# A change to a kernel

A Trainium2 kernel in raw Bass. Each change is traced through the code before it is run; then its result is given, and at the end why.

## The inputs

The reference program's inputs, by name, type and shape:

~~~text
x: float32 [6250, 128]
src: int32 [100000]
dst: int32 [100000]
edge_attr_128: float32 [100000, 128]
L0_gnn_W1: float32 [256, 128]
L0_gnn_b1: float32 [128]
L0_gnn_W2: float32 [128, 128]
L0_gnn_b2: float32 [128]
L0_gnn_W3: float32 [128, 128]
L0_gnn_b3: float32 [128]
L0_gnn_ln_w: float32 [128]
L0_gnn_ln_b: float32 [128]
L1_gnn_Wq: float32 [2, 128, 128]
L1_gnn_bq: float32 [2, 128]
L1_gnn_Wk: float32 [2, 128, 128]
L1_gnn_bk: float32 [2, 128]
L1_gnn_Wv: float32 [2, 128, 128]
L1_gnn_bv: float32 [2, 128]
L1_gnn_Wo: float32 [2, 128, 128]
L1_gnn_bo: float32 [2, 128]
L1_gnn_Wpos: float32 [2, 128, 128]
L1_gnn_bpos: float32 [2, 128]
L1_gnn_Wdeg: float32 [2, 1, 128]
L1_gnn_bdeg: float32 [2, 128]
L1_gnn_ln1_g: float32 [2, 128]
L1_gnn_ln1_b: float32 [2, 128]
L1_gnn_ln2_g: float32 [2, 128]
L1_gnn_ln2_b: float32 [2, 128]
L1_gnn_W1: float32 [2, 128, 512]
L1_gnn_b1: float32 [2, 512]
L1_gnn_W2: float32 [2, 512, 128]
L1_gnn_b2: float32 [2, 128]
~~~

## The kernel

This version passes the check below. Parts that the changes do not touch are left out, as marked.

~~~python
from contextlib import ExitStack
import concourse.bass as bass
from concourse import mybir
ALU = mybir.AluOpType
ACT = mybir.ActivationFunctionType
AX_X = mybir.AxisListType.X
F32 = mybir.dt.float32
BF16 = mybir.dt.bfloat16
I32 = mybir.dt.int32
ENGINE = mybir.EngineType
P = 128
N, E, D = 6250, 100000, 128
HEADS, HD, LAYERS, FF = 8, 16, 2, 512
MW = D + HEADS
# ... lines 15 to 26 left out
QUAD, QUADS = 4, 16
BODY = QUAD * QUADS
# ... lines 29 to 31 left out
AT_QUADS = AT_BODIES * QUADS
# ... lines 33 to 37 left out
GROUP = 4
# ... lines 39 to 48 left out
DVE_SLOTS = ((0, 1), (1,))
# ... lines 50 to 65 left out
SPAN = QUADS // 2
ARENA = (2 * KV_SLOTS * D + (SEL_SLOTS * QUAD + QUAD + SELT_SLOTS * QUAD) * P + 2 * QUAD * D + 2 * QUAD * (MW + 3 * HEADS)
         + UNIT * (4 * D + 2 * P + FF + 3 * D))
LAG = 3
UPDATE_SLOT = 1
# ... lines 71 to 85 left out
class Table:
    def __init__(self, no, name, edges, tiles, steps, src):
        self.no, self.name, self.edges, self.tiles = no, name, edges, tiles
        self.chunks = -(-tiles // P)
        self.step_chunks = -(-steps // P)
        self.rows, self.steps = self.chunks * P, self.step_chunks * P
        self.last_start = E - edges
        self.repeated = tiles * edges - E
        self.src = src
        self.width = edges * (2 if src else 1) + 1
def gnn_kernel(nc, A, out):
# ... lines 97 to 101 left out
    with ctx:
# ... lines 103 to 119 left out
        agg = sb("aggregate", [P, NT, MW])
        iota_n = sb("iota_n", [P, P])
        ident = sb("ident", [P, P])
# ... lines 123 to 149 left out
        bank = ctx.enter_context(nc.psum_tensor("bank", [P, 8, 512], F32))
        class Area:
            def __init__(self, *regions):
                self.regions, self.used = regions, [0] * len(regions)
# ... lines 154 to 169 left out
        src_lo, src_hi = [area.take(HIST_PAD // 2)[0:HIST_ROWS, :].bitcast(BF16) for _ in range(2)]
# ... lines 171 to 194 left out
        place_i = [area.take(AT.step_chunks, 1).bitcast(I32) for _ in range(3)]
        place_f = [area.take(AT.step_chunks, 1) for _ in range(4)]
# ... lines 197 to 200 left out
        per_unit = [area.take(DUOS, 1) for _ in range(12)]
        family = [area.take(FAMILIES * DUOS, 1) for _ in range(3)]
        grid = [area.take(max(DUOS * DUOS, AT.step_chunks * FAMILIES * DUOS), 1) for _ in range(2)]
# ... lines 204 to 214 left out
        raw_qkv = [area.take(3 * D, 1) for _ in range(LAYERS)]
        raw_pos = [area.take(D, 1) for _ in range(LAYERS)]
        pos_t = [area.take(D, 1) for _ in range(LAYERS)]
        raw_a = [area.take(3 * D, 1) for _ in range(LAYERS)]
        bqkv_row = [area.take(3 * D, 1)[0:1, :] for _ in range(LAYERS)]
        cols_l = [area.take(7 + FF // P, 1) for _ in range(LAYERS)]
        bc_l = [area.take(3 * P, 1).rearrange("p (i n) -> p i n", i=3) for _ in range(LAYERS)]
# ... lines 222 to 229 left out
        msg = area.take(2 * QUAD * MW).rearrange("p (k j c) -> p k j c", k=2, j=QUAD)
# ... lines 231 to 385 left out
        def pool_prepare(pool):
# ... lines 387 to 393 left out
            pool.memset(ident[:, :], 1.0)
# ... lines 395 to 400 left out
            pool.affine_select(out=ident[:, :], in_=ident[:, :], pattern=[[1, P]], compare_op=ALU.is_equal, fill=0.0, base=0,
# ... lines 402 to 427 left out
        def dve_prepare(dve):
# ... lines 429 to 436 left out
            dve.tensor_copy(iota_n[:, :], iota_i[:, 0:P])
# ... lines 438 to 529 left out
        def dve_count_steps(dve):
# ... lines 531 to 536 left out
            odd_tiles = iota_n[:, 0:FULL * DUO].rearrange("p (u t) -> p u t", t=DUO)[:, :, 1:2]
            dve.tensor_tensor(second, AT.step_id, AT.off, ALU.is_gt)
            link(dve, dve.tensor_tensor(lower, AT.ftile.unsqueeze(1).to_broadcast([P, n, k]),
                                        iota_n[:, 1:NT].unsqueeze(2).to_broadcast([P, n, k]), ALU.is_lt))
# ... lines 541 to 548 left out
        def dve_order_steps(dve, part):
            first, mid, steps, count, key, rank, begin, gone, special, offset, some, double = per_unit
            lo, hi, value = (f.rearrange("p (f u) -> p f u", u=DUOS) for f in family)
            units = iota_n[:, 0:DUOS]
            f, m, c, g, x, o, e, d = (t[:, 0:FULL] for t in (first, mid, steps, gone, special, offset, some, double))
# ... lines 554 to 558 left out
            if part == 0:
                dve.wait_ge(s_ahead, 1)
                both = bank[:, AHEAD_BANK, 0:NT - 1].rearrange("p (u t) -> p u t", t=DUO)
                dve.memset(first[:, 0:1], 0.0)
# ... lines 563 to 569 left out
                link(dve, dve.tensor_copy(first[:, 1:DUOS], both[:, :, 1]))
                dve.scalar_tensor_tensor(out=x, in0=f, scalar=1.0, in1=m, op0=ALU.add, op1=ALU.max)
                link(dve, dve.tensor_tensor(c, first[:, 1:DUOS], f, ALU.subtract))
# ... lines 573 to 576 left out
            if part == 1:
# ... lines 578 to 583 left out
                link(dve, dve.tensor_tensor(value[:, 0, :], first, lo[:, 0, :], ALU.subtract))
# ... lines 585 to 616 left out
        def dve_weights(dve, n):
            if n == 0:
                dve.wait_ge(s_wl, 16 * WL_LOADS)
                for l in range(LAYERS):
                    c = cols_l[l]
                    dve.tensor_tensor(raw_pos[l], raw_pos[l], ident[:, :], ALU.add)
# ... lines 623 to 701 left out
        def pe_prepare(pe):
            def columns_to_row(b, columns):
                for k in range(ES.step_chunks):
                    last = pe.transpose(bank[0:1, b, k * P:(k + 1) * P], columns[:, k:k + 1], ident[:, :])
# ... lines 706 to 713 left out
            for k in range(ES.step_chunks):
                for j in range(ES_SUB):
                    last = pe.transpose(bank[:, 6 + k, j * P:(j + 1) * P],
                                        ES.rel[:, k, :].rearrange("s (p j) -> s p j", j=ES_SUB)[:, :, j], ident[:, :])
            last.then_inc(s_relt, 1)
        def pe_weights(pe, n):
            for l in range(LAYERS):
                b = bank[:, W_BANK + l, :]
                pe.wait_ge(s_wprep, 1 + 2 * n + l)
                if n == 0:
                    pe.transpose(b[:, 0:P], raw_pos[l], ident[:, :])
# ... lines 725 to 734 left out
        def pe_attention_table(pe, n):
            def rows(b, source, chunks):
                for i, k in enumerate(chunks):
                    last = pe.transpose(bank[:, b + i // 4, i % 4 * P:(i % 4 + 1) * P], source[:, k, :], ident[:, :])
# ... lines 739 to 756 left out
        def sp_edge_sums(sp):
            sp.wait_ge(s_start_in, 1)
            def body(i, first, last):
                _, starts = nc.values_load_multi_w_load_instructions(
                    es_start[0:1, bass.ds(i * 2 * ES_SLOTS, 2 * ES_SLOTS)], engines=(ENGINE.SP,), min_val=0, max_val=E - ES_EDGES,
                    skip_runtime_bounds_check_because=CLAMPED)
                for n in range(ES_SLOTS if last else 2 * ES_SLOTS):
                    if not first:
# ... lines 765 to 773 left out
        def run_rounds(eng, body, between=None):
            body(0, True, False)
            stops = (1,) + (STOPS if between else ()) + (ES_BODIES - 1,)
            for n, (lo, hi) in enumerate(zip(stops, stops[1:])):
                if n:
                    between(lo)
                with eng.Fori(lo, hi) as i:
                    body(i, False, False)
            body(ES_BODIES - 1, False, True)
        def act_edge_sums(act):
            act.wait_ge(s_tab, 1)
            def build(m, h, first):
                before = m * ACT_SLOTS
                for n in range(ACT_SLOTS):
                    if not first:
                        act.wait_ge(es_sel_act, before + n + 1 - ACT_SLOTS)
                    for j in range(ES_SUB):
                        last = act.activation(es_dist[:, n, j, :], iota_n[:, :], ACT.Abs, scale=-1.0,
# ... lines 792 to 799 left out
            def body(i, first, last):
                for h in range(1 if last else 2):
                    build(i * 2 + h, h, first and h == 0)
            run_rounds(act, body)
        def pool_edge_sums(pool):
            pool.wait_ge(s_tab, 1)
            def body(i):
# ... lines 807 to 809 left out
                for j in range(ES_SUB):
                    one = pool.tensor_scalar(es_sel[:, 1, s, j, :], iota_n[:, :], es_dst[:, m * ES_SLOTS + s, j:j + 1], None, ALU.is_equal)
# ... lines 812 to 836 left out
        def pe_edge_sums(pe):
            def body(i, first, last_body):
                for h in range(2):
                    m = i * 2 + h
                    for s in range(0 if last_body and h == 1 else ES_SLOTS):
# ... lines 842 to 848 left out
                        if not (first and h == 0):
# ... lines 850 to 855 left out
                    for c in range(HIST_ROUND):
                        last = pe.matmul(bank[:, 0, 0:NT], oh_lo[h][:, :, c], oh_hi[h][:, c, :], start=first and h == 0 and c == 0,
# ... lines 858 to 871 left out
        def dve_edge_sums(dve):
# ... lines 873 to 881 left out
            def select(m, h, s):
                if not (isinstance(m, int) and m < 2):
                    dve.wait_ge(es_summed, (m - 2) * ES_SLOTS + s + 1)
                dve.tensor_tensor(es_sel[:, h, s, :, :], iota_n[:, :].unsqueeze(1).to_broadcast([P, ES_SUB, P]),
                                  es_dst[:, bass.ds(m * ES_SLOTS + s, 1), :].rearrange("p s j -> p (s j)").unsqueeze(2)
                                  .to_broadcast([P, ES_SUB, P]), ALU.is_equal).then_inc(es_sel_dve, 1)
            def body(i, first, last):
                _, tiles = nc.values_load_multi_w_load_instructions(
                    es_nt[0:1, bass.ds(i * 2 * ES_SLOTS, 2 * ES_SLOTS)], engines=(ENGINE.DVE,), min_val=0, max_val=NT - 1,
                    skip_runtime_bounds_check_because=CLAMPED)
                def add(m, h, s):
                    dve.wait_ge(es_summed, m * ES_SLOTS + s + 1)
                    if not (first and h == 0 and s == 0):
# ... lines 895 to 897 left out
                for h in range(1 if last else 2):
                    m = i * 2 + h
                    if not (first and h == 0):
# ... lines 901 to 905 left out
                    ahead = () if last else DVE_SLOTS[1 - h]
                    for s in range(2, ES_SLOTS):
                        if s - 2 < len(ahead):
                            select(m + 1, 1 - h, ahead[s - 2])
# ... lines 910 to 967 left out
        def steps_of(who, t):
            return {
                "pe": ("zt", "h1", "h2", "o", "xt") + each("qkv", t),
# ... lines 971 to 979 left out
        class Unit:
            def __init__(self, n, i=0):
                self.b, self.t = n % BUFS, unit_tiles(n) if isinstance(i, int) else UNIT
                self.before = n // BUFS + i
                self.base = (n + i * BUFS) * UNIT
                self.again = n >= BUFS
                self.cols = self.t * P
# ... lines 987 to 999 left out
        def run_units(eng, step, between=None):
            wide = 4 + (eng is nc.sync)
# ... lines 1002 to 1004 left out
            for n in range(BUFS):
                step(*at(n))
                if between is not None:
                    between(eng, n)
            with eng.Fori(0, rounds) as i:
# ... lines 1010 to 1013 left out
        def dense_done(eng):
            for b in range(BUFS):
                units = range(b, UNITS, BUFS)
                for who in ("pe", "act", "dve", "pool"):
                    eng.wait_ge(step_sem[who, b], sum(len(steps_of(who, unit_tiles(n))) for n in units))
                for name, n in TRANSFERS.items():
                    eng.wait_ge(move_sem[name, b], 16 * n * len(units))
# ... lines 1021 to 1023 left out
        def sp_dense(sp):
# ... lines 1025 to 1035 left out
            def step(a, _, __, d, e):
# ... lines 1037 to 1049 left out
        def pool_dense(pool):
            def rstd(u, k):
                neg_mean, var_eps, factor, shift = stat_rows(u)
                pool.wait_ge(*done("dve", f"var{k}", u))
                pool.tensor_tensor(factor, var_eps, half_neg[:, 0:u.t], ALU.pow).then_inc(unit_sem("pool", u), 1)
                pool.wait_ge(*done("pool", f"rstd{k}", u))
                pool.tensor_tensor(shift, factor, neg_mean, ALU.mult).then_inc(unit_sem("pool", u), 1)
            def add_row(u, o, a, row):
                pool.tensor_tensor(o[u.b][:, 0:u.t, :], a[u.b][:, 0:u.t, :], row.to_broadcast([P, u.t, D]), ALU.add
                                   ).then_inc(unit_sem("pool", u), 1)
            def mlp_step(a, c, d, e):
                if d:
                    pool.wait_ge(*done("pool", "zw", d))
                    pool.tensor_tensor(xo[d.b][:, 0:d.t, :], z[d.b][:, 0:d.t, :], xb[d.b][:, 0:d.t, :], ALU.add
                                       ).then_inc(unit_sem("pool", d), 1)
                if a:
                    rstd(a, 0)
                if d:
                    rstd(d, 2)
                if c:
                    pool.wait_ge(*done("act", "z0", c))
                    add_row(c, xb, xb, rows_0[:, 2:3, :])
                    rstd(c, 1)
                if d:
                    rstd(d, 3)
                if c:
                    pool.wait_ge(*done("act", "z1", c))
# ... lines 1077 to 1083 stand in the diff
                last.then_inc(unit_sem("pe", u), 1)
            def product(u, side, w, cols, start=True, stop=True):
                return pe.matmul(bank[:, 2 * u.b + side, 0:u.cols], w, cols, start=start, stop=stop)
            def node_product(u, side, act_rows, w):
                for t in range(u.t):
                    last = pe.matmul(bank[:, 2 * u.b + side, t * P:(t + 1) * P], act_rows[u.b][:, t * P:(t + 1) * P], w,
                                     start=True, stop=True)
                last.then_inc(unit_sem("pe", u), 1)
            def project(u, tiles):
                for t in tiles:
                    if t >= u.t:
                        continue
                    if t >= 2:
                        pe.wait_ge(*done("dve", f"qkv{t - 2}", u))
                    o = bank[:, 2 * u.b + t % 2, 0:3 * D]
                    pe.matmul(o, t_sb[u.b][:, t * P:(t + 1) * P], w_qkv[0][:, :], start=True, stop=False)
                    pe.matmul(o, ones_3[:, :], bias_rows[0][:, :], start=False, stop=True).then_inc(unit_sem("pe", u), 1)
            def free(u):
                if u.again:
                    pe.wait_ge(*done("dve", "self", u, 1))
            def mlp_step(a, c, d, e):
                if c:
# ... lines 1106 to 1116 stand in the diff
                    pe.wait_ge(*done("act", "h2_sb", c))
                    node_product(c, 0, h2_t, w3_0[:, :])
                if e:
                    pe.wait_ge(*done("act", "xt_sb", e))
# ... lines 1121 to 1126 stand in the diff
                    project(e, (2, 3))
            return mlp_step
        def act_dense(act):
            def move(u, side, dest, func=ACT.Copy, **kw):
                act.activation(dest[:, 0:u.cols], bank[:, 2 * u.b + side, 0:u.cols], func, **kw).then_inc(unit_sem("act", u), 1)
            def normalise(u, k, rows, dest, func=ACT.Identity):
                _, _, factor, shift = stat_rows(u)
                act.wait_ge(*done("pool", f"shift{k}", u))
                for t in range(u.t):
                    last = act.activation(dest[u.b][:, t, :], rows[u.b][:, t, :], func, bias=shift[:, t:t + 1], scale=factor[:, t:t + 1])
                last.then_inc(unit_sem("act", u), 1)
            def exp(u):
                act.wait_ge(*done("dve", "att", u))
                act.activation(u.nodes(agg, D, MW), att_s[u.b][:, 2, 0:u.t * HEADS].rearrange("p (t h) -> p t h", h=HEADS),
                               ACT.Exp).then_inc(unit_sem("act", u), 1)
            def free(u):
                if u.again:
                    for name in TRANSFERS:
                        if name != "loaded":
                            act.wait_ge(*moved(name, u, 1))
            def mlp_step(a, c, d, e):
                if c:
                    act.wait_ge(*done("pe", "h2", c))
                    move(c, 1, h2_t[c.b], ACT.Relu, bias=cols_0[:, 1:2])
                if e:
                    act.wait_ge(*done("pe", "xt", e))
# ... lines 1153 to 1158 left out
                if a:
                    act.wait_ge(*done("pe", "zt", a))
# ... lines 1161 to 1171 left out
        def dve_dense(dve):
            def count(u, ins):
                ins.then_inc(unit_sem("dve", u), 1)
            def stats(u, k, rows):
                neg_mean, var_eps, _, _ = stat_rows(u)
# ... lines 1177 to 1209 left out
            def loop_messages(u):
                rows = qkv[u.b][:, 0:u.t, :]
                dve.wait_ge(*done("act", "exp", u))
                count(u, dve.tensor_tensor(u.nodes(agg).rearrange("p t (h c) -> p t h c", h=HEADS),
                                           rows[:, :, 2 * D:3 * D].rearrange("p t (h c) -> p t h c", h=HEADS),
                                           u.nodes(agg, D, MW).unsqueeze(3).to_broadcast([P, u.t, HEADS, HD]), ALU.mult))
# ... lines 1216 to 1237 left out
        def scale_steps(k):
            return (f"bn{k}", f"mean{k}", f"var{k}", f"seed{k}") + tuple(
                f"{what}{k}_{n}" for n in range(NEWTON) for what in ("square", "ratio", "root")) + (f"shift{k}",)
        def update_steps(who, t, part):
            return {
                "pe": (("aggt", "o", "zt") + each("up", UPS) + ("down",), ("xt",) + each("qkv", t)),
# ... lines 1244 to 1246 left out
        SLOT = {"sums": UPDATE_SLOT, "x1": 2,
                "aggt": 2, "aggt_sb": 2, "o": 3, "x": 3, "stats0": 5, "z0": 6,
                "zt": 7, "zt_sb": 7, "up": 8, "up_sb": 8,
                "down": 9, "y": 9, "keep": 10, "stats1": 10, "z1": 11,
                "xt": 12, "xt_sb": 12, "qkv": 13, "qkv_add": 14,
                "logits": 14, "exp": 14, "messages": 15, "send": 15}
        GAPS, PE_GAPS = 9, 2
        GAP = {"guard": (SLOT["sums"], 8), "inverse": (SLOT["sums"] + 1, 0), "an": (SLOT["sums"] + 1, 1),
               "stats0": (SLOT["x"] + 1, 8), "stats1": (SLOT["y"] + 1, 4),
# ... lines 1256 to 1263 left out
        update_sem = {(who, part, b): sem(f"{who}_{('update', 'project')[part]}{b}") for who in WHO for part in PARTS for b in SETS}
        update_move = {(name, b): sem(f"update_{name}{b}") for name in UPDATE_TRANSFERS for b in SETS}
        class Updated:
            def __init__(self, l, j, base, b=0):
                self.l, self.j, self.base, self.b = l, j, base, b
                self.t = UPDATE_TILES[b]
                self.cols = self.t * P
                self.again = not (isinstance(j, int) and j == 0)
                self.more = l + 1 < LAYERS
            def __getitem__(self, name):
                return upd[self.b][name]
            def bank(self, side):
                return bank[:, UPDATE_BANKS[self.b][side], 0:self.cols]
# ... lines 1277 to 1279 left out
                return buf[:, bass.ds(self.base, self.t), lo:hi]
            def degree(self):
                return deg[:, bass.ds(self.base, self.t)]
            def rows(self, d):
                if self.t == 1:
                    return d[(NT - 1) * P:min(d.shape[0], NPAD), :].rearrange("(t p) c -> p t c", t=1)
                return d[0:FULL * DUO * P, :].rearrange("(t p) c -> p t c", p=P)[:, bass.ds(self.base, DUO), :]
            def atts(self, i):
                return att_s[self.b][:, i, 0:self.t * HEADS]
            def stats(self, k):
                b = BUFS - 1 if k == 1 and self.b == 0 else self.b
                rows = norm_stat[b][:, :, :].rearrange("p i t -> p (i t)")
                mean_var = rows[:, 0:2 * self.t].rearrange("p (t w) -> p t w", w=2)
                return mean_var, [rows[:, i * UNIT:i * UNIT + self.t] for i in range(2, 6)], bn[b][:, 0:self.t, :]
            def sem(self, who, part=0):
                return update_sem[who, part, self.b]
            def done(self, who, step):
                part = int(step not in update_steps(who, self.t, 0))
                steps = update_steps(who, self.t, part)
                return self.sem(who, part), len(steps) * self.j + steps.index(step) + 1 + update_count(who, part, self.b, self.l)
            def moved(self, name, back=0):
                return (update_move[name, self.b],
                        16 * UPDATE_TRANSFERS[name][self.l] * (self.j - back + 1) + update_moves(name, self.b, self.l))
        def update_count(who, part, b, layers):
            return len(update_steps(who, UPDATE_TILES[b], part)) * UPDATE_UNITS[b] * (min(layers, LAYERS - 1) if part else layers)
        def update_moves(name, b, layers):
            return 16 * sum(UPDATE_TRANSFERS[name][:layers]) * UPDATE_UNITS[b]
# ... lines 1307 to 1314 stand in the diff
                self.bases = [None, None]
            def load(self, j, n):
                if self.engine is None:
                    return [None] * n
                _, bases = nc.values_load_multi_w_load_instructions(
                    unit_base[0:1, bass.ds(j, n)], engines=(self.engine,), min_val=0,
                    max_val=NT - 1 - DUO, skip_runtime_bounds_check_because=CLAMPED)
                return list(bases)
            def __call__(self, i, r, *gap):
                h, r = r // SPAN, r % SPAN
                counted = not isinstance(i, int)
                newest = i * 2 + (h - LAG)
                begins, ends = counted or newest >= 0, counted or newest > 0
                if r == 0 and gap in ((), (self.loads_at,)):
                    if ends:
                        self.bases = self.load(newest - 1, 2)
                    elif begins:
                        self.bases = [None] + self.load(newest, 1)
                if ends:
                    self.stages(SPAN + r, Updated(self.l, newest - 1, self.bases[0]), *gap)
                if begins:
                    self.stages(r, Updated(self.l, newest, self.bases[1]), *gap)
            def rest(self):
                bases = self.load(FULL - 2, 2)
                before = Updated(self.l, FULL - 2, bases[0])
                rest = Updated(self.l, 0, bases[1], 1), Updated(self.l, 0, NT - 1, 2)
                gaps = [(g,) for g in range(self.gaps)] if self.gaps else [()]
                for gap in gaps:
                    self.stages(SPAN, before, *gap)
# ... lines 1344 to 1349 stand in the diff
                            self.stages(BEHIND[r], before, *gap)
        assert 2 * AT_BODIES - LAG == FULL - 1
        def update_done(eng, l):
            for b in SETS:
                for who in WHO:
                    for part in PARTS:
                        if part == 0 or l + 1 < LAYERS:
                            eng.wait_ge(update_sem[who, part, b], update_count(who, part, b, l + 1))
                for name in UPDATE_TRANSFERS:
                    if UPDATE_TRANSFERS[name][l]:
                        eng.wait_ge(update_move[name, b], update_moves(name, b, l + 1))
        def sp_update(sp, l):
            def stages(r, u):
                if r == SLOT["x1"] and not u.more:
                    if u.again:
                        sp.wait_ge(*u_before(u).done("pe", "down"))
                        sp.sem_inc(Z.turn, 1)
                    sp.dma_start(u["x1"], u.rows(x1_dram)).then_inc(update_move["x1", u.b], 16)
                if r == SLOT["keep"]:
                    sp.wait_ge(*u.done("act", "y"))
                    sp.sem_inc(Z.turn, 1)
                    o = u.nodes(xcur) if u.more else u.rows(out)
                    sp.dma_start(o, u["y"][0:o.shape[0], :, :]).then_inc(update_move["kept", u.b], 16)
                if r == SLOT["send"] and u.more:
                    sp.wait_ge(*u.done("dve", f"qkv{u.t - 1}"))
                    sp.sem_inc(Z.turn, 1)
                    sp.dma_start(u.rows(kv_dram[l + 1]), u["qkv"][:, :, D:3 * D]).then_inc(update_move["out", u.b], 16)
                    sp.dma_start(u.nodes(q_all), u["qkv"][:, :, 0:D]).then_inc(update_move["out", u.b], 16)
            return stages
        def pe_update(pe, l):
            def transposes(u, rows, part):
                for t in range(u.t):
                    last = pe.transpose(u.bank(0)[:, t * P:(t + 1) * P], rows[:, t, :], ident[:, :])
                last.then_inc(u.sem("pe", part), 1)
            def node_product(u, weights, acts, row, *plus):
                o = u.bank(1)
                pe.matmul(o, ones_f[0:1, :], row.unsqueeze(1).to_broadcast([1, u.t, D]), start=True, stop=True)
                for a in plus:
                    pe.matmul(o, ident[:, :], a, start=False, stop=True, skip_group_check=True)
# ... lines 1389 to 1393 left out
            def up(u, gap):
                for k in range(gap * UPS // 2, (gap + 1) * UPS // 2):
# ... lines 1396 to 1400 left out
            def project(u, gap):
                for t in range(gap, min(gap + 1, u.t)):
# ... lines 1403 to 1405 left out
            def stages(r, u, gap):
                if r == SLOT["up"]:
                    if gap == 0:
                        pe.wait_ge(*u.done("act", "zt_sb"))
                    up(u, gap)
                if r == SLOT["qkv"] and u.more:
                    if gap == 0:
                        pe.wait_ge(*u.done("act", "xt_sb"))
                    project(u, gap)
                if gap == 0:
                    return
                if r == SLOT["aggt"]:
                    pe.wait_ge(*u.done("dve", "an"))
                    transposes(u, u["z"], 0)
                if r == SLOT["o"]:
                    pe.wait_ge(*u.done("act", "aggt_sb"))
                    node_product(u, [w_o[l][:, :]], [u["t"]], rows_l[l][0:1, 0, :], u.nodes(xcur)).then_inc(u.sem("pe"), 1)
                if r == SLOT["zt"]:
# ... lines 1424 to 1427 left out
                if r == SLOT["down"]:
# ... lines 1429 to 1432 left out
                if r == SLOT["xt"] and u.more:
                    pe.wait_ge(*u.done("act", "z1"))
                    transposes(u, u["zn"], 1)
            return stages
        def act_update(act, l):
            def move(u, side, dest, func=ACT.Copy, part=0, **kw):
                act.activation(dest, u.bank(side), func, **kw).then_inc(u.sem("act", part), 1)
            def normalise(u, k, rows, dest):
                _, factor, _, shift = u.stats(k)[1]
# ... lines 1442 to 1445 left out
            def gelu(u):
                for k in range(UPS):
                    if k % 2 == 0:
                        act.wait_ge(*u.done("pe", f"up{k + 1}"))
                    act.activation(u["hid"][:, k * u.cols:(k + 1) * u.cols], u.chunk(k), ACT.Gelu, bias=b_up[l][:, k:k + 1]
                                   ).then_inc(u.sem("act"), 1)
            def stages(r, u):
                if r == SLOT["aggt_sb"]:
                    act.wait_ge(*u.done("pe", "aggt"))
                    move(u, 0, u["t"])
                if r == SLOT["x"]:
                    act.wait_ge(*u.done("pe", "o"))
                    move(u, 1, u["x"].rearrange("p t d -> p (t d)"))
                if r == SLOT["z0"]:
                    normalise(u, 0, u["x"], u["z"])
                if r == SLOT["zt_sb"]:
                    act.wait_ge(*u.done("pe", "zt"))
                    move(u, 0, u["t"])
                if r == SLOT["up_sb"]:
                    gelu(u)
                if r == SLOT["y"]:
# ... lines 1467 to 1471 left out
                if u.more:
                    if r == SLOT["z1"]:
                        normalise(u, 1, u["y"], u["zn"])
                    if r == SLOT["xt_sb"]:
                        act.wait_ge(*u.done("pe", "xt"))
                        move(u, 0, u["tn"], part=1)
                    if r == SLOT["exp"]:
                        act.wait_ge(*u.done("dve", "att"))
                        act.activation(u.atts(5), u.atts(2), ACT.Exp).then_inc(u.sem("act", 1), 1)
            return stages
        def dve_update(dve, l):
# ... lines 1483 to 1488 left out
            def stats(u, k, rows, hop):
# ... lines 1490 to 1506 left out
                for n in range(NEWTON):
                    if hop == 4 + 3 * n:
                        dve.wait_ge(*u.done("dve", f"root{k}_{n - 1}" if n else f"seed{k}"))
                        count(u, dve.scalar_tensor_tensor(out=part, in0=root, scalar=-0.5, in1=root, op0=ALU.mult, op1=ALU.mult), k)
                    if hop == 5 + 3 * n:
                        dve.wait_ge(*u.done("dve", f"square{k}_{n}"))
                        count(u, dve.tensor_tensor(part, part, var_eps, ALU.mult), k)
                    if hop == 6 + 3 * n:
                        dve.wait_ge(*u.done("dve", f"ratio{k}_{n}"))
                        count(u, dve.scalar_tensor_tensor(out=root, in0=part, scalar=1.5, in1=root, op0=ALU.add, op1=ALU.mult), k)
                if hop == 4 + 3 * NEWTON:
                    dve.wait_ge(*u.done("dve", f"root{k}_{NEWTON - 1}"))
# ... lines 1519 to 1526 left out
            def loop(u, at):
# ... lines 1528 to 1545 left out
                if at == GAP["weights"]:
                    dve.wait_ge(*u.done("act", "exp"))
                    count(u, dve.tensor_copy(u.nodes(agg, D, MW), u.atts(5).rearrange("p (t h) -> p t h", h=HEADS)))
# ... lines 1549 to 1551 left out
            def weighted(u, at):
                if at == GAP["guard"]:
                    count(u, dve.tensor_scalar(u.atts(3).rearrange("p (t h) -> p t h", h=HEADS), u.nodes(agg, D, MW), SUM_GUARD, None, ALU.add), 0)
# ... lines 1555 to 1563 left out
            def stages(r, u, gap):
                at = (r, gap)
                if u.more:
                    loop(u, at)
                weighted(u, at)
                for k, rows, ready in ((0, "x", "x"), (1, "y", "y")):
                    hop = (r - GAP[f"stats{k}"][0]) * GAPS + gap - GAP[f"stats{k}"][1]
                    if 0 <= hop < STAT_HOPS and (k == 0 or u.more):
                        if hop == 0:
                            dve.wait_ge(*u.done("act", ready))
                        stats(u, k, u[rows], hop)
            return stages
        class Attention:
            def __init__(self):
                self.kv_in = sems("kv_loaded", KV_QUADS)
                self.idx = sem("idx_staged")
                self.turn = sem("gather_turn")
                self.sel = sem("sel_ready")
                self.dist = sem("dist_ready")
                self.selt = sem("selt_ready")
                self.selt_sb = sem("selt_copied")
                self.qe = sem("q_spread")
                self.prod = sem("prod_ready")
                self.att = sem("att_chain")
                self.logit = sem("logits_ready")
                self.ex = sem("exp_ready")
                self.msg = sem("msg_ready")
                self.sum = sem("summed")
# ... lines 1592 to 1597 stand in the diff
            for i in range(LAG + 1):
                body(i, i == 0, False)
            with eng.Fori(LAG + 1, AT_BODIES - 1) as i:
                body(i, False, False)
            body(AT_BODIES - 1, False, True)
        def gathers(r):
            return QUAD - TWICE if r == QUADS - 1 else QUAD
        def gathered(bodies, r):
            per_body = [sum(gathers(q) for q in range(r % KV_QUADS, n, KV_QUADS)) for n in (r + 1, QUADS)]
            return 16 * (per_body[0] + bodies * per_body[1])
        def pool_attention(pool, l):
            k0 = l * AT_QUADS
            def body(i, first, last):
                for r in range(QUADS):
                    slot = r % (KV_QUADS)
                    k = i * QUADS + r
                    if not (first and r < KV_QUADS):
                        pool.wait_ge(Z.msg, k0 + k - KV_QUADS + 1)
                    half = r * QUAD // KV_SLOTS
                    if slot == 0:
                        pool.wait_ge(Z.idx, (k0 // QUADS + i) * HALVES + half + 1)
                    pool.sem_inc(Z.turn, 1)
                    for j in range(gathers(r)):
                        n = slot * QUAD + j
                        pool.indirect_dma_start(kv[:, n, :], None, kv_dram[l], bass.IndirectOffsetOnAxis(idx_stage[:, half % 2, n:n + 1], 0)
                                                ).then_inc(Z.kv_in[slot], 16)
            run_bodies(pool, body)
        def sp_attention(sp, l):
            update = Updates(sp, l, sp_update(sp, l))
            def body(i, first, last):
                for r in range(QUADS):
                    update(i, r)
            run_bodies(sp, body)
            update.rest()
        def act_attention(act, l):
            k0 = l * AT_QUADS
            update = Updates(act, l, act_update(act, l))
            def select(k, r, step, first):
                if not first:
                    act.wait_ge(Z.sel, (k0 + k))
                for j in range(QUAD):
                    m = act.activation(dist[:, j, :], iota_n[:, :], ACT.Abs, bias=at_negdst[:, bass.ds(step + j, 1)])
                m.then_inc(Z.dist, 1)
                act.wait_ge(Z.dist, k0 + k + 1)
                if not (isinstance(k, int) and k < SEL_SLOTS):
                    act.wait_ge(Z.sum, (k0 + k - SEL_SLOTS + 1) * QUAD)
                act.activation(sel[:, r % SEL_SLOTS, :, :], dist, ACT.Relu, scale=-1.0, bias=1.0).then_inc(Z.sel, 1)
            def copy_t(k, r):
                act.wait_ge(Z.selt, k0 + k + 1)
                if not (isinstance(k, int) and k < SELT_SLOTS):
                    act.wait_ge(Z.qe, k0 + k - SELT_SLOTS + 1)
                act.activation(sel_t[:, r % SELT_SLOTS, :, :], bank[:, ATT_BANK[0][r % 2], :].rearrange("p (j e) -> p j e", j=QUAD),
                               ACT.Copy).then_inc(Z.selt_sb, 1)
            def body(i, first, last):
                for r in range(QUADS):
                    k = i * QUADS + r
                    if not (last and r + 3 >= QUADS):
                        copy_t(k + 3, r + 3)
                    if not (last and r + 5 >= QUADS):
                        select(k + 5, r + 5, (i * QUADS + r + 5) * QUAD, False)
                    act.wait_ge(Z.logit, k0 + k + 1)
                    if not (first and r < 2):
                        act.wait_ge(Z.sum, (k0 + k - 1) * QUAD)
                    act.activation(msg[:, r % 2, :, D:MW], att[:, r % 2, 2, :].rearrange("p (j h) -> p j h", j=QUAD),
                                   ACT.Exp).then_inc(Z.ex, 1)
                    update(i, r)
            select(0, 0, 0, True)
            select(1, 1, QUAD, False)
            for n in range(3):
                copy_t(n, n)
# ... lines 1668 to 1676 stand in the diff
                    pe.wait_ge(Z.selt_sb, k0 + k - 1)
                for j in range(QUAD):
                    m = pe.transpose(bank[:, ATT_BANK[0][r % 2], j * P:(j + 1) * P], sel[:, r % SEL_SLOTS, j, :], ident[:, :])
                m.then_inc(Z.selt, 1)
            def load_tiles(step, n):
                _, tiles = nc.values_load_multi_w_load_instructions(
                    at_nt[0:1, bass.ds(step, n)], engines=(ENGINE.PE,), min_val=0, max_val=NT - 1,
                    skip_runtime_bounds_check_because=CLAMPED)
                return tiles
            def spread(k, r, tiles):
                pe.wait_ge(Z.selt_sb, k0 + k + 1)
                if not (isinstance(k, int) and k < 2):
                    pe.wait_ge(Z.prod, k0 + k - 1)
                for j in range(QUAD):
                    m = pe.matmul(bank[:, ATT_BANK[1][r % 2], j * D:(j + 1) * D], sel_t[:, r % SELT_SLOTS, j, :],
                                  q_all[:, bass.ds(tiles[j], 1), :].rearrange("p t d -> p (t d)"), start=True, stop=True)
                m.then_inc(Z.qe, 1)
            def sums(k, r):
                pe.wait_ge(Z.msg, k0 + k + 1)
                for j in range(QUAD):
                    if j % 2 == 0 and not (isinstance(k, int) and k < 1):
                        pe.wait_ge(Z.added, (k0 + k - 1) * QUAD + j + 2)
                    pe.matmul(sums_of(j), sel[:, r % SEL_SLOTS, j, :], msg[:, r % 2, j, :],
                              start=True, stop=True).then_inc(Z.sum, 1)
            def body(i, first, last):
                for r in range(QUADS):
                    k = i * QUADS + r
                    if r % GROUP == 0:
                        ahead = load_tiles((k + 2) * QUAD, (min(GROUP, QUADS - 2 - r) if last else GROUP) * QUAD)
                    if not (last and r + 4 >= QUADS):
                        transposes(k + 4, r + 4)
# ... lines 1708 to 1713 stand in the diff
            for n in range(4):
                transposes(n, n)
            begin = load_tiles(0, 2 * QUAD)
            for n in range(2):
                spread(n, n, begin[n * QUAD:])
            run_bodies(pe, body)
            sums(AT_QUADS - 1, QUADS - 1)
            update.rest()
        def dve_attention(dve, l):
            k0 = l * AT_QUADS
            update = Updates(dve, l, dve_update(dve, l))
            def load_tiles(step, n):
                _, tiles = nc.values_load_multi_w_load_instructions(
                    at_nt[0:1, bass.ds(step, n)], engines=(ENGINE.DVE,), min_val=0, max_val=NT - 1,
                    skip_runtime_bounds_check_because=CLAMPED)
                return tiles
            def add(k, j, tile):
                dve.wait_ge(Z.sum, (k0 + k) * QUAD + j // 2 * 2 + 2)
                if not (isinstance(k, int) and k * QUAD + j == 0):
                    dve.wait_ge(Z.added, (k0 + k) * QUAD + j)
                a = agg[:, bass.ds(tile, 1), :].rearrange("p t c -> p (t c)")
                dve.tensor_tensor(a, sums_of(j), a, ALU.add).then_inc(Z.added, 1)
            def weigh(k, r):
                dve.wait_ge(Z.ex, k0 + k + 1)
                if not (isinstance(k, int) and k < 2):
                    dve.wait_ge(Z.sum, (k0 + k - 1) * QUAD)
                s = r * QUAD % KV_SLOTS
                dve.tensor_tensor(msg[:, r % 2, :, 0:D].rearrange("p j (h c) -> p j h c", h=HEADS),
                                  kv[:, s:s + QUAD, D:2 * D].rearrange("p j (h c) -> p j h c", h=HEADS),
                                  msg[:, r % 2, :, D:MW].unsqueeze(3).to_broadcast([P, QUAD, HEADS, HD]), ALU.mult).then_inc(Z.msg, 1)
            def stage_indices(i, half):
                dve.tensor_copy(idx_stage[:, half % 2, :], at_src[:, bass.ds(i * BODY + half * KV_SLOTS, KV_SLOTS)]).then_inc(Z.idx, 1)
            def stage_first():
                for half in range(2):
                    stage_indices(0, half)
            def body(i, first, last):
                for r in range(QUADS):
                    k = i * QUADS + r
                    a = att[:, r % 2, :, :]
                    s = r * QUAD % KV_SLOTS
                    dve.wait_ge(Z.qe, k0 + k + 1)
                    dve.wait_ge(Z.kv_in[s // QUAD], gathered(k0 // QUADS + i, r))
                    dve.tensor_tensor(prod[:, r % 2, :, :], bank[:, ATT_BANK[1][r % 2], :].rearrange("p (j d) -> p j d", j=QUAD),
                                      kv[:, s:s + QUAD, 0:D], ALU.mult).then_inc(Z.prod, 1)
                    update(i, r, 0)
                    if (r + 1) % KV_QUADS == 0 and not (last and r // KV_QUADS + 2 >= HALVES):
                        stage_indices(i, r // KV_QUADS + 2)
                    if r % 2 == 0 and not (first and r < 2):
                        tiles = load_tiles((k - 2) * QUAD, 2 * QUAD)
# ... lines 1763 to 1776 stand in the diff
                    dve.wait_ge(Z.att, 3 * (k0 + k) + 1)
                    dve.tensor_tensor(a[:, 1, :], a[:, 0, :], a[:, 0, :], ALU.is_equal).then_inc(Z.att, 1)
                    dve.tensor_scalar(a[:, 2, :], a[:, 0, :], -CLIP, CLIP, ALU.max, ALU.min).then_inc(Z.att, 1)
                    update(i, r, 5)
                    join(2)
                    update(i, r, 6)
                    dve.wait_ge(Z.att, 3 * (k0 + k) + 3)
                    dve.tensor_tensor(a[:, 2, :], a[:, 2, :], a[:, 1, :], ALU.mult).then_inc(Z.logit, 1)
                    update(i, r, 7)
                    join(3)
                    update(i, r, 8)
            if l == 0:
                stage_first()
            run_bodies(dve, body)
            weigh(AT_QUADS - 1, QUADS - 1)
            tiles = load_tiles(AT_STEPS - 2 * QUAD, 2 * QUAD)
            for n, tile in enumerate(tiles):
                add(AT_QUADS - 2 + n // QUAD, n % QUAD, tile)
            if l + 1 < LAYERS:
                stage_first()
            update.rest()
        @block.vector
        def _(dve):
            dve_prepare(dve)
            dve_edge_sums(dve)
            dve.wait_ge(s_w0, 16 * W0_LOADS)
# ... lines 1803 to 1810 left out
        def _(sp):
# ... lines 1812 to 1823 left out
        def _(act):
# ... lines 1825 to 1835 left out
        def _(pool):
# ... lines 1837 to 1851 left out
        def _(pe):
# ... lines 1853 to 1880 left out
~~~

## The check

Each version is built for the chip and then run in the instruction-level simulator with its race detector on. The run must end, and the outputs must be finite and agree with the reference within bounds. A version can fail by a data race, a semaphore race, a deadlock, NaN or inf, wrong values, a read of memory that it has not written, or a refusal by the build. The simulator fills memory that was never written with NaN and refuses most reads of bytes that still belong to an earlier tile.

## Change 1, to the kernel above

~~~diff
--- before.py
+++ after.py
@@ -1077,7 +1077,14 @@
                     pool.tensor_tensor(z[c.b][:, 0:c.t, :], z[c.b][:, 0:c.t, :], rows_0[:, 1:2, :].to_broadcast([P, c.t, D]), ALU.mult
                                        ).then_inc(unit_sem("pool", c), 1)
             return mlp_step
+        SPARE = 120
+        def idle_products(pe, o, n):
+            for _ in range(n):
+                pe.matmul(o, ident[:, :], iota_n[:, 0:SPARE], start=True, stop=True)
+        FILL_BANK = 5
         def pe_dense(pe):
+            def spare(u, side):
+                return bank[:, 2 * u.b + side, 0:SPARE]
             def transposes(u, rows, side):
                 for t in range(u.t):
                     last = pe.transpose(bank[:, 2 * u.b + side, t * P:(t + 1) * P], rows[u.b][:, t, :], ident[:, :])
@@ -1106,11 +1113,15 @@
                     pe.wait_ge(*done("act", "zt_sb", c))
                     product(c, 0, w1_0[:, 0, :], t_sb[c.b][:, 0:c.cols], stop=False)
                     product(c, 0, w1_0[:, 1, :], c.nodes(agg, 0, P), start=False).then_inc(unit_sem("pe", c), 1)
+                    idle_products(pe, spare(c, 1), 2 if a else 8)
                     pe.wait_ge(*done("act", "h1_sb", c))
                     product(c, 1, w2_0[:, :], h1_t[c.b][:, 0:c.cols]).then_inc(unit_sem("pe", c), 1)
+                    idle_products(pe, spare(c, 0), 2)
                 if e and isinstance(e.base, int) and e.base == 0:
                     pe.wait_ge(s_wprep, 6 + LAYERS)
                 if e:
+                    if not c:
+                        idle_products(pe, spare(e, 1), 4)
                     pe.wait_ge(*done("act", "z3", e))
                     transposes(e, z, 1)
                 if c:
@@ -1121,6 +1132,8 @@
                     project(e, (0, 1))
                 if a:
                     free(a)
+                    if not c:
+                        idle_products(pe, bank[:, FILL_BANK, 256:256 + SPARE], 14)
                     pe.wait_ge(*done("act", "z0", a))
                     transposes(a, z, 0)
                 if e:
@@ -1307,8 +1320,8 @@
         def u_before(u):
             return Updated(u.l, u.j - 1, None, u.b)
         class Updates:
-            def __init__(self, eng, l, stages):
-                self.eng, self.l, self.stages = eng, l, stages
+            def __init__(self, eng, l, stages, ahead=lambda r, *gap: None):
+                self.eng, self.l, self.stages, self.ahead = eng, l, stages, ahead
                 self.engine = {nc.vector: ENGINE.DVE, nc.sync: ENGINE.SP, nc.tensor: ENGINE.PE}.get(eng)
                 self.gaps = {ENGINE.DVE: GAPS, ENGINE.PE: PE_GAPS}.get(self.engine)
                 self.loads_at = 3 if self.engine is ENGINE.DVE else 0
@@ -1344,6 +1357,7 @@
                 self.eng.wait_ge(Z.added, (self.l + 1) * AT_STEPS)
                 for r in range(1, 2 * SPAN):
                     for gap in gaps:
+                        self.ahead(r, *gap)
                         for u in rest:
                             self.stages(r, u, *gap)
                         if r in BEHIND:
@@ -1592,6 +1606,8 @@
                 self.added = sem("added")
         Z = Attention()
         ATT_BANK = ((0, 1), (2, 3), 4)
+        def beside_sums():
+            return bank[:, ATT_BANK[2], MW:MW + SPARE]
         def sums_of(j):
             return bank[:, ATT_BANK[2] + j // 2, j % 2 * 256:j % 2 * 256 + MW]
         def run_bodies(eng, body):
@@ -1668,9 +1684,14 @@
                 select(n + 2, n + 2, (n + 2) * QUAD, False)
             run_bodies(act, body)
             update.rest()
+        LAST_IDLE = {12: 2, 13: 2, 14: 10, 15: 3}
+        REST_IDLE = {(SLOT["zt"], 0): 4, (SLOT["up"] + 1, 0): 6, (SLOT["xt"], 0): 8}
         def pe_attention(pe, l):
             k0 = l * AT_QUADS
-            update = Updates(pe, l, pe_update(pe, l))
+            def between_units(r, gap):
+                if (r, gap) in REST_IDLE and (l + 1 < LAYERS or r != SLOT["xt"]):
+                    idle_products(pe, beside_sums(), REST_IDLE[r, gap])
+            update = Updates(pe, l, pe_update(pe, l), between_units)
             def transposes(k, r):
                 pe.wait_ge(Z.sel, k0 + k + 1)
                 if not (isinstance(k, int) and k < 2):
@@ -1708,6 +1729,8 @@
                     if not (last and r + 2 >= QUADS):
                         spread(k + 2, r + 2, ahead[r % GROUP * QUAD:])
                     update(i, r, 0)
+                    if last and r in LAST_IDLE:
+                        idle_products(pe, beside_sums(), LAST_IDLE[r])
                     if not (first and r == 0):
                         sums(k - 1, (r - 1) % QUADS)
                     update(i, r, 1)
@@ -1763,14 +1786,14 @@
                     def join(j):
                         if not (first and r < 2):
                             add(k - 2, j, tiles[r % 2 * QUAD + j])
-                    if not (first and r == 0):
-                        weigh(k - 1, (r - 1) % QUADS)
+                    join(0)
                     update(i, r, 1)
                     dve.wait_ge(Z.prod, k0 + k + 1)
                     dve.tensor_reduce(a[:, 0, :], prod[:, r % 2, :, :].rearrange("p j (h c) -> p (j h) c", h=HEADS), AX_X,
                                       ALU.add).then_inc(Z.att, 1)
                     update(i, r, 2)
-                    join(0)
+                    if not (first and r == 0):
+                        weigh(k - 1, (r - 1) % QUADS)
                     update(i, r, 3)
                     join(1)
                     update(i, r, 4)
~~~

### Trace

1. The hunks, in order.
- Hunk 1: adds `SPARE = 120`, `idle_products` (matmuls of `ident` by `iota_n[:, 0:120]`, `start=True, stop=True`, no wait, no increment), `FILL_BANK = 5`, and `spare(u, side)` = bank `2 * u.b + side`, columns 0:120.
- Hunk 2: dense PE step; idle products into `spare(c, 1)` after h1, `spare(c, 0)` after h2, `spare(e, 1)` before xt when c is absent.
- Hunk 3: after `free(a)`, when c is absent, 14 idle products into bank 5, columns 256:376.
- Hunks 4 and 5: `Updates` takes an `ahead` hook, called in `rest()`.
- Hunk 6: `beside_sums()` = bank 4, columns 136:256.
- Hunk 7: `between_units` writes `beside_sums()` during PE's `rest()`.
- Hunk 8: idle products into `beside_sums()` in the last body at r = 12 to 15.
- Hunk 9: DVE's `join(0)` and `weigh(k - 1)` swap places; semaphores `Z.sum`, `Z.added`, `Z.msg`, `Z.ex`.

2. Operands. `ident` is [128, 128], `iota_n[:, 0:120]` is [128, 120], both made by `sb` with no dtype given, both in SBUF; the output is [128, 120] fp32 inside one bank. `pool_prepare` writes `ident` and `dve_prepare` writes `iota_n`; PE has waited on later work of both engines before the dense steps. `start=True` clears written-bits of the bank, but every group that follows on those banks opens with `start=True`, and no idle product falls between the two h1 matmuls.

3. `spare(c, 1)` after h1. Side 1's next writer is the h2 product, on the same queue. Its earlier user on buffer `c.b` is the previous unit: xt (`transposes(e, z, 1)`) and `project` on side `t % 2`. `free(a)` waits `done("dve", "self", u, 1)` before the same unit's zt transposes, which precede its c stage. The step tuple naming "self" is left out, so its place after the qkv reads is not printed; h2 rests on that same wait.

4. `spare(c, 0)` after h2. Side 0 holds h1. The line `pe.wait_ge(*done("act", "h1_sb", c))` stands before it, so ScalarE has finished reading side 0. The next writer is `node_product(c, 0, ...)`. ScalarE reads side 1 meanwhile, another bank. Closed.

5. `spare(e, 1)` when c is absent. Side 1 last held h2 of that unit, and PE waited `h2_sb` before `node_product` in its c step. Closed.

6. Bank 5, columns 256:376, when a is present and c is absent: the first step. If `BUFS` is 3, bank 5 is side 1 of buffer 2, whose unit has not yet reached its c stage in that step. `BUFS`, `W_BANK` and `AHEAD_BANK` are left out, so a clash with the weight or ordering work cannot be traced.

7. Layout of bank 4. `sums_of(0)` is bank 4, 0:136; `sums_of(1)` is bank 4, 256:392; `sums_of(2)` and `sums_of(3)` are bank 5. `beside_sums()` shares no column with them but shares bank 4 on all four quadrants. The Trainium skill, "PSUM — Partial Sum Buffer", states that a TensorE write and a VectorE read in one bank and quadrant collide even at disjoint columns. So each idle product needs ordering against DVE's `add(·, 0)` and `add(·, 1)`.

8. `between_units` in `rest()`. `self.eng.wait_ge(Z.added, (self.l + 1) * AT_STEPS)` precedes the loop that calls `ahead`, so all adds of the layer are complete. The next layer's adds wait `Z.sum`, raised by matmuls issued later, and the Trainium skill, "TensorE: Matmul & The Clock Gate", states that matmuls end in program order. Whether `UPDATE_BANKS` names bank 4 for the rest sets is left out.

9. `LAST_IDLE`: when does DVE read bank 4? At trip k, PE issues the idle products, then `sums(k - 1)`. The previous trip issued `sums(k - 2)`, which raises `Z.sum` to (k0+k−2)·4+2 after j = 1. That releases `add(k - 2, 0)` and `add(k - 2, 1)`, which DVE runs as `join(0)` and `join(1)` in its own trip k. The guard `pe.wait_ge(Z.added, (k0 + k - 1) * QUAD + j + 2)` sits inside `sums`, hence after the idle products.

10. Does an earlier PE wait in that trip cover those adds? Write K for the first quad of the last body, l = 0.
- r = 12: `transposes` is skipped (16 ≥ 16). `spread(K+14)` waits `Z.prod` ≥ K+13, the product of quad K+12, which is the first DVE instruction of trip K+12. `join(0)` = `add(K+10, 0)` comes after it on DVE. Its wait `Z.sum` ≥ 4(K+10)+2 was supplied in PE's trip K+11. So DVE goes from the product to the bank 4 read while PE goes from `spread` to two writes of bank 4.
- `Z.selt_sb` ≥ K+15 is raised by ScalarE at its trip K+11 before the `Z.logit` wait, so it carries nothing of DVE's trip K+12.
- r = 14 and 15: `spread` is skipped too; 10 and 3 idle products stand against `add(K+12, 0..1)` and `add(K+13, 0..1)`.

11. Does `update(i, r, 0)` close it? With `SPAN` = 8, r = 12 gives h = 1 and stages 12 and 4 at gap 0. At gap 0 only `SLOT["up"]` = 8 and `SLOT["qkv"]` = 13 act, so nothing is emitted. At r = 13, stage 13 waits ScalarE's `xt_sb` from slot 12, a chain from earlier trips, and only when `u.more`. At r = 14 and 15 the stages are 14, 6 and 15, 7, and gap 0 emits nothing. In the other direction the idle products increment no semaphore, and the adds wait only on sums issued before them. Neither side orders the pair: a PE write and a DVE read of bank 4 are unordered in every run.

12. The DVE swap: can it hang? `join(0)` at trip k needs `sums(k - 2)` j = 0, 1. That needs `Z.msg` ≥ k0+k−1 from `weigh(k - 2)`, issued in DVE's trip k−1, and adds of quad k−3, also trip k−1. PE's trip k−1 `spread` needs the product of quad k−1, already issued. `weigh(k - 1)` needs all of `sums(k - 3)` and the exp of quad k−1, which needs the logit from trip k−1. At k = 0 both are skipped; at k = 1 only `weigh(0)` runs; at k = 2 `tiles` is loaded before `join(0)`. The tail `weigh` and adds are unchanged. No cycle forms.

13. The swap and data. `weigh` keeps its waits on `Z.ex` and `Z.sum`; `add` keeps its chain on `Z.added`, with joins still in order 0 to 3. Increment counts are unchanged. `join(0)` now precedes update gaps 1 and 2; the update's reads of `agg` belong to units `LAG` spans behind, and the lines fixing their gaps are partly left out. The move does bring the bank 4 read of `join(0)` closer to the product that PE's `spread` waits for at r = 12.

14. Weighing. The dense idle products close where printed (steps 4, 5); bank 5 rests on unprinted constants. The certain finding is steps 9 to 11: in the last body of layer 0, idle matmuls write bank 4 while `add(k - 2, 0)` and `add(k - 2, 1)` may read it, with no semaphore between. The columns are disjoint, so values stay right if only bytes are compared, but the conflict is by bank. The forecast is a PSUM bank race.

Verdict before the run: it fails with a data race (chance of passing: 36 in 100).

### Result

The version failed with a data race.

~~~text
PsumBankConflict: PSUM bank conflict (core 0): PE WRITE(bank) and the earlier DVE READ(bank) both use PSUM bank 4, partitions 0-31, and nothing orders them: the earlier instruction is DVE instruction #4303 and engine PE is only synchronized with DVE instructions through #4299.
Prior Instruction I-11349 : DVE TensorTensor out=[dt.float32@aggregate_set:R[DVE_tmp_11354][[6664, 128], [1, 136]]] in=[dt.float32@bank_set+2304:[[4096, 128], [1, 136]], dt.float32@aggregate_set:R[DVE_tmp_11354][[6664, 128], [1, 136]]] op=AluOpType.add  update:S[added]++1
Current Instruction I-36691 :  PE Matmult out=[dt.float32@bank_set+2184:[[4096, 128], [1, 120]]] in=[dt.float32@iota_n_set:[[128, 128], [1, 120]], dt.float32@ident_set:[[128, 128], [1, 128]]] start_tensor_calc=True stop_tensor_calc=True tile_size=(128, 128) tile_position=(0, 0) 
~~~

## Trying a fix

Steps 9 to 11 found this fault. Offset 2184 is bank 4, column 136, `beside_sums()`; the DVE read at 2304 is column 256, `sums_of(1)`, read by `add(k - 2, 1)`. That read, #4303, lies past #4299, the last that PE waited for. `LAST_IDLE` needs a bank without live readers: bank 0 after `spread(K+14)`.

~~~diff
--- before.py
+++ after.py
@@ -1731,5 +1731,5 @@
                     update(i, r, 0)
                     if last and r in LAST_IDLE:
-                        idle_products(pe, beside_sums(), LAST_IDLE[r])
+                        idle_products(pe, bank[:, ATT_BANK[0][0], 0:SPARE], LAST_IDLE[r])
                     if not (first and r == 0):
                         sums(k - 1, (r - 1) % QUADS)
~~~

The last transposes into bank 0 are those of quad K+14. ScalarE's `copy_t` reads them, and `spread(K+14)` at r = 12 waits `Z.selt_sb` ≥ k0+K+15, which counts that copy. From there to the end of the body bank 0 has no printed reader, so all four idle groups are ordered, with no new wait and no deadlock. The risks are left-out `UPDATE_BANKS` and the bank 4 products in `rest()`, which follow the full `Z.added` wait but could meet a rest unit's reader. Chance of passing: 80 in 100.

The patched version passed the check.

The pass confirms that `LAST_IDLE` was the conflicting call; the patched version was not run on a chip. The patch cures the fault: all four idle groups stay in place with their counts, now in bank 0, and no wait is added, so nothing of the change is given up. That no update unit reads bank 0 during the body rests on the left-out `UPDATE_BANKS`. The bank 4 products in `rest()` passed too, but no run tested that hunk alone.

## Why change 1 failed

The deciding rule is that of the Trainium skill, "PSUM — Partial Sum Buffer": two engines in one bank and quadrant need ordering even at disjoint columns. Before the change, PE's only printed bank 4 writes in the body were the real sums, each pair after quad 0 of a layer behind its own `Z.added` wait inside `sums`. A chip is harmed when the two accesses overlap in time: status 1004 and mostly wrong reads (not run).

The trace in hindsight. Steps 7 and 9 decided it and hold: a shared bank 4, and the `Z.added` guard standing after the idle products. Steps 10 and 11 looked for other covering waits and rightly found none. The message gives neither r nor the layer, so step 14's layer 0 stays likely. Steps 3, 6, 8 and 13 rested on left-out lines: the place of "self", `BUFS`, `W_BANK`, `AHEAD_BANK`, `UPDATE_BANKS` and the update gaps. The patched version keeps the dense idle products, the bank 5 write, bank 4 in `rest()` and the DVE swap, so those doubts close for the simulator's check only.

To carry over. When filler matmuls are added into unused columns of a PSUM bank, list the other engines' accesses to that whole bank in the quadrants that the filler writes. Check that TensorE has waited for the earlier ones before the filler, not only in the real matmul group that follows it, and that each later one waits for the filler or for a matmul issued after it.
